# A change to a kernel

A Trainium2 kernel in raw Bass. Each change is traced through the code before it is run; then its result is given, and at the end why.

## The inputs

From the reference program:

~~~python
kernel_name = 'mk_gps_d1_gnn_r16_95bb1b'
~~~

The reference program's inputs, by name, type and shape:

~~~text
x: float32 [3125, 256]
src: int32 [100000]
dst: int32 [100000]
edge_attr_16: float32 [100000, 16]
L0_gnn_W_l: float32 [256, 256]
L0_gnn_b_l: float32 [256]
L0_gnn_W_r: float32 [256, 256]
L0_gnn_b_r: float32 [256]
L0_gnn_W_e: float32 [256, 16]
L0_gnn_att: float32 [4, 64]
L0_gnn_bias: float32 [256]
L0_mix_Wq: float32 [4, 256, 256]
L0_mix_Wk: float32 [4, 256, 256]
L0_mix_Wv: float32 [4, 256, 256]
L0_mix_Wo: float32 [4, 256, 256]
L0_mix_bo: float32 [4, 256]
L0_mix_ln1_g: float32 [4, 256]
L0_mix_ln1_b: float32 [4, 256]
L0_mix_W1: float32 [4, 256, 1024]
L0_mix_b1: float32 [4, 1024]
L0_mix_W2: float32 [4, 1024, 256]
L0_mix_b2: float32 [4, 256]
L0_mix_ln2_g: float32 [4, 256]
L0_mix_ln2_b: float32 [4, 256]
L0_ffn_Wr: float32 [256, 8]
L0_ffn_W1s: float32 [256, 1024]
L0_ffn_b1s: float32 [1024]
L0_ffn_W2s: float32 [1024, 256]
L0_ffn_b2s: float32 [256]
L0_ffn_W1p: float32 [8, 256, 1024]
L0_ffn_b1p: float32 [8, 1024]
L0_ffn_W2p: float32 [8, 1024, 256]
L0_ffn_b2p: float32 [8, 256]
~~~

## The kernel

This version passes the check below. Parts that the changes do not touch are left out, as marked.

~~~python
from contextlib import ExitStack
import numpy as np
import concourse.bass as bass
from concourse import mybir
F32 = mybir.dt.float32
I32 = mybir.dt.int32
U32 = mybir.dt.uint32
ALU = mybir.AluOpType
ACT = mybir.ActivationFunctionType
AX = mybir.AxisListType
N, D = 3125, 256
P = 125
# ... lines 13 to 20 left out
EXPERTS = 8
E, ED = 100000, 16
TE = 128
# ... lines 24 to 31 left out
IG = 4
BSTEPS = 7
BI = IG * BSTEPS
# ... lines 35 to 38 left out
STEPS = NB * BSTEPS
RING = 2 * BSTEPS
ROUNDS = STEPS // RING
CH = -(-IG * STEPS // 128)
ITEMS = 128 * CH
RI = IG * RING
STAGED = RI * (ROUNDS + 2)
ZSLOTS = NT * D // (IG * GD)
EARLY = 4
LTS = BSTEPS
# ... lines 49 to 75 left out
def layer_norm(v, s, tag, n, src, dst, st, mv, ve, rstd):
    v.sem_inc(s[tag + "_seen"], 1)
# ... lines 78 to 81 left out
def norm_scales(v, s, tag, n, st, mv, ve):
    v.wait_ge(s[tag + "_stats"], GT * n + GT)
    v.sem_inc(s[tag + "_seen"], 1)
# ... lines 85 to 110 left out
def row(x, g, j):
    return x[:, g * GT + j, :] if isinstance(g, int) else x[:, bass.ds(g * GT + j, 1), :].rearrange("p a d -> p (a d)")
def picked(a, l):
    if isinstance(l, int):
        return a[l]
    return a[bass.ds(l, 1)].rearrange("a b c -> (a b) c" if len(a.shape) == 3 else "a b -> (a b)")
def mixer(nc, s, XS, KK, ident, w, x, xn_d, sums_d, xx_d, ln1, scale0, HT, wide, kept, next_w, next_wr, next_b1):
    with ExitStack() as c:
# ... lines 119 to 180 left out
        def _(sp):
# ... lines 182 to 196 left out
            sp.sem_inc(s["m_ln1_w"], 32)
# ... lines 198 to 219 left out
        def _(p):
# ... lines 221 to 227 left out
            def group(a, g):
                return a[:, g * GT:(g + 1) * GT, :] if isinstance(g, int) else a[:, bass.ds(g * GT, GT), :]
            def parts_of(g):
                rows = slice(g * GN, (g + 1) * GN) if isinstance(g, int) else bass.ds(g * GN, GN)
# ... lines 232 to 234 left out
            def summed(g, n):
                p.wait_ge(s["m_parts"], 48 * n + 48)
                p.sem_inc(s["m_seen"], 1)
# ... lines 238 to 241 left out
                p.sem_inc(s["m_seen"], 1)
# ... lines 243 to 246 left out
            def next_parts(g):
                p.wait_ge(s["m_xx"], 16 * g)
                p.sem_inc(s["m_seen"], 1)
# ... lines 250 to 283 left out
        def _(pe):
            def cols(g, j):
                return slice((g * GT + j) * P, (g * GT + j + 1) * P) if isinstance(g, int) else bass.ds((g * GT + j) * P, P)
# ... lines 287 to 504 left out
        def _(v):
# ... lines 506 to 519 left out
            def group_cols(g):
                return lambda k: HT[:, k, g * GN:(g + 1) * GN] if isinstance(g, int) else HT[:, k, bass.ds(g * GN, GN)]
# ... lines 522 to 552 left out
            def add_rows(l, g, base, parity, n):
                v.wait_ge(s["m_biased"], 2 * NG * l + n + 1)
                v.sem_inc(s["m_bias_seen"], 1)
                added(l, g, base, parity, range(GT))
            def biased(l, g, which):
                x = XS[:, g * GT:(g + 1) * GT, :] if isinstance(g, int) else XS[:, bass.ds(g * GT, GT), :]
# ... lines 559 to 564 left out
            def added_with_stats(l, g, base, parity, n):
                v.wait_ge(s["m_biased"], 2 * NG * l + n + 1)
                v.sem_inc(s["m_bias_seen"], 1)
                for j in range(GT + 1):
                    if j < GT:
                        added(l, g, base, parity, (j,))
                    if j:
                        v.wait_ge(s["m_o_out"], PER_O * l + base + j + 2)
                        v.sem_inc(s["m_ln_seen"], 1)
# ... lines 574 to 577 left out
            for name, k in (("m_t_out", 1), ("m_o_out", 2), ("m_gelu", 2)):
                v.sem_inc(s[name], k)
            for g in range(2):
                if g:
                    v.wait_ge(s["m_ln_out"], GT)
                    v.sem_inc(s["m_ln_out"], GT)
# ... lines 584 to 588 left out
            v.sem_inc(s["m_ln_out"], 2 * GT)
            v.wait_ge(s["m_first_out"], 2 * GT)
            v.sem_inc(s["m_ln_out"], 2 * GT)
            def ln1_out(l, g, ln=ln1):
                out_transposed(PER_T * l + FILL_LN1[g], group_cols(g), ln)
            def layer(l, last):
                def q_out(g):
                    out_transposed(PER_T * l + FILL_Q[g], group_cols(g))
                def k_less(g):
                    if g == 0:
                        v.wait_ge(s["m_kmax_rows"], l + 1)
                        v.sem_inc(s["m_k_seen"], 1)
# ... lines 601 to 657 left out
                v.sem_inc(s["m_bias_seen"], 1)
# ... lines 659 to 715 left out
def graph_attention(nc, s, zone, XS, ident, x, xn_d, g, sums_d, scratch, ln1, ln1_of, scale0):
    key_d, dl_d, eat_d, ea_d, xl_d, wl_d, tl_d, breaks_d, any_d = (scratch[n] for n in ("key", "dl", "eat", "ea", "xl", "wl", "tl", "breaks", "any"))
    by_head = lambda a: a.rearrange("p (h d) -> p h d", h=GH)
    with ExitStack() as keep:
# ... lines 720 to 722 left out
        SRCX = kept("g_srcx", [TE, ITEMS], I32)
        DLX = kept("g_dlx", [TE, ITEMS])
        WP = kept("g_wp", [1, ITEMS // IG], I32)
# ... lines 726 to 728 left out
        with ExitStack() as c:
# ... lines 730 to 765 left out
            wf = sb("i_wf", [1, ITEMS // IG, 2])
# ... lines 767 to 866 left out
            def _(p):
# ... lines 868 to 887 left out
                for k in range(CH):
                    at = bass.IndirectOffsetOnAxis(ap=tile_i[:, k:k + 1], axis=0)
                    p.indirect_dma_start(out=src_i[:, k, :], out_offset=None, in_=g["src"], in_offset=at).then_inc(s["i_src" if k else "i_src0"], 16)
                    p.indirect_dma_start(out=dst_i[:, k, :], out_offset=None, in_=g["dst"], in_offset=at).then_inc(s["i_dst"], 16)
# ... lines 892 to 894 left out
                    elif k == 1:
                        at = bass.IndirectOffsetOnAxis(ap=tile_i[:, 0:1], axis=0)
                        p.indirect_dma_start(out=eaT[:, :], out_offset=None, in_=g["eaT"], in_offset=at).then_inc(s["i_ea"], 16)
                        p.indirect_dma_start(out=ea[:, :], out_offset=None, in_=g["ea"], in_offset=at).then_inc(s["i_ea"], 16)
# ... lines 899 to 913 left out
                for n in range(IG * EARLY):
                    p.indirect_dma_start(out=zone[:, n * GD:(n + 1) * GD], out_offset=None, in_=xl_d,
                                         in_offset=bass.IndirectOffsetOnAxis(ap=SRCX[:, n:n + 1], axis=0)).then_inc(s["g_early"], 16)
                p.wait_ge(s["g_early"], 16 * IG * EARLY)
# ... lines 918 to 1084 left out
                        v.wait_ge(s["i_inside"], 1)
                        v.scalar_tensor_tensor(out=ok[:, 0, :, :], in0=dl[:, :, :], scalar=0.0, in1=ok[:, 1, :, :], op0=ALU.is_ge, op1=ALU.mult).then_inc(s["i_inside"], 1)
                    elif w == 5:
                        v.wait_ge(s["i_inside"], 2)
                        v.tensor_tensor(ok[:, 0, :, :], ok[:, 0, :, :], dst_f[:, :, :], ALU.mult).then_inc(s["i_key"], 1)
                    elif w == FLAGS:
                        v.wait_ge(s["i_beside"], 32)
                    if 1 <= w - TURNS < CH:
                        rows_turned(w - TURNS)
                    if FLAGS <= w < FLAGS + 2:
                        b = beside[w - FLAGS]
                        v.tensor_tensor(b, b, ok[:, 0, :, :], ALU.not_equal).then_inc(s["i_unlike"], 1)
                    elif FLAGS + 2 <= w < FLAGS + 4:
                        n = w - FLAGS - 2
                        v.wait_ge(s["i_unlike"], n + 1)
                        v.tensor_scalar(beside[n], beside[n], LOW, None, ALU.mult).then_inc(s["i_breaks"], 1)
                    elif FLAGS + 4 <= w < FLAGS + 6:
                        n = w - FLAGS - 4
                        v.wait_ge(s["i_breaks"], n + 1)
                        v.tensor_reduce(anyb[:, n, :], beside[n], AX.X, ALU.min).then_inc(s["i_any"], 1)
                for w in range(NW):
                    v.wait_ge(s["p_lr"], NW + w + 1)
                    v.tensor_tensor(XRW[0:WN, w, :], pP[0:WN, w % 4, 0:GD], blr[:, 1, :], ALU.add).then_inc(s["p_xr"], 1)
                    between(w)
                v.wait_ge(s["i_any_turned"], 1)
                v.tensor_copy(anyT[:, :], pN[0:2 * CH, 0:128]).then_inc(s["i_anyT"], 1)
        with ExitStack() as mid:
            ACC = mid.enter_context(nc.sbuf_tensor("g_acc", [WN, NW, MW], F32))
            with ExitStack() as c:
                def sb(name, shape, dt=F32):
                    return c.enter_context(nc.sbuf_tensor(name, shape, dt))
                ring = sb("a_g", [TE, RING - ZSLOTS, IG, GD])
                LT = sb("a_lt", [128, LTS, IG, TE])
                DB = sb("a_db", [WN, 2, IG, TE])
                IX = sb("a_ix", [TE, 2, BI], I32)
                R = sb("a_r", [TE, IG, GD])
                AX_ = sb("a_alpha", [TE, 2, GH, BP])
                BR = sb("c_breaks", [CP, 2, 2, TE])
                ANY = sb("c_any", [1, 2, 2, GH, BP])
                FB = sb("c_fb", [CP, 2, TE])
                PC = sb("c_pc", [CP, 2, TE])
                ST = sb("c_state", [1, 2, 2, CP + 1])
                IN = sb("c_init", [CP, 2])
                PCX = sb("c_pcx", [TE, 2, BI, GH, 2])
                fade = sb("c_fade", [1, GH])
                one = sb("c_one", [1, 1])
                low = sb("c_low", [1, GH])
                minus = sb("c_minus", [1, GH])
                M = sb("b_m", [TE, 2, IG, MW])
                OH = sb("b_oh", [TE, 2, IG, WN])
                TIX = sb("a_tix", [RI, 1], I32)
                STG = sb("a_stage", [RI, 2, ED * TE])
                node = sb("a_node", [128, 1])
                nodes = sb("b_nodes", [TE, WN])
                pS = c.enter_context(nc.psum_tensor("a_pS", [128, IG, 512], F32))
                pM = c.enter_context(nc.psum_tensor("b_pM", [128, 2, 512], F32))
                pA = c.enter_context(nc.psum_tensor("c_pA", [128, 512], F32))
                pY = c.enter_context(nc.psum_tensor("c_pY", [128, 512], F32))
                block = c.enter_context(nc.Block())
                TILES_AT, GATHER_AT, STORE_AT = 0, 2, 5
                def by_item(row):
                    return row.rearrange("p (h i) -> p h i", h=GH)
                def gathered(k):
                    if k < ZSLOTS:
                        return zone[:, k * IG * GD:(k + 1) * IG * GD].rearrange("p (i d) -> p i d", i=IG)
                    return ring[:, k - ZSLOTS, :, :]
                def rounds(eng, slot):
                    for t in range(RING):
                        slot(0, 0, t)
                    with nc.Fori(1, ROUNDS, engines=[eng.engine], head_slot={eng.engine: 0}) as i:
                        base = eng.snap(RING * i)
                        for t in range(RING):
                            slot(i, base, t)
                def tail(slot):
                    for t in range(ADD):
                        slot(ROUNDS, STEPS, t)
                def wait(eng, name, base, c):
                    if not isinstance(base, int) or base + c > 0:
                        eng.wait_ge(s[name], base + c)
                def exists(base, t, k):
                    return not isinstance(base, int) or 0 <= base + t + k < STEPS
                def at_start(i):
                    return isinstance(i, int) and i == 0
                def rows_landed(i, t):
                    return 64 * i if t < EARLY else 64 * i + 64
                def chain_of(i, t):
                    tau = t % BSTEPS
                    if not isinstance(i, int):
                        return tau, t // BSTEPS == 0, 2 * i if t // BSTEPS == 0 else 2 * i + 1
                    n = 2 * i + t // BSTEPS
                    return (tau, t // BSTEPS == 0, n) if 1 <= n <= NB else (None, None, None)
                def four(base, c):
                    at = IG * (base + c)
                    return slice(at, at + IG) if isinstance(at, int) else bass.ds(at, IG)
                @block.sync
                def _(sp):
                    def sources(i, par, batch):
                        at = batch * BI
                        at = slice(at, at + BI) if isinstance(at, int) else bass.ds(at, BI)
                        sp.dma_start(IX[:, par, :], SRCX[:, at]).then_inc(s[f"a_ix{par}"], 16)
                    def nodes_of(base, c, k):
                        sp.dma_start(DB[:, k, :, :], dl_d[four(base, c), :].rearrange("i e -> (i e)").unsqueeze(0).broadcast_to([WN, IG * TE])
                                     .rearrange("p (i e) -> p i e", i=IG)).then_inc(s[f"a_db{k}"], 16)
                    def attributes_of(base, c, k):
                        sp.dma_start(LT[WN:128, k, :, :], eat_d[four(base, c), :].rearrange("i (c e) -> c i e", c=ED)).then_inc(s[f"a_eat{k}"], 16)
                    def breaks_of(batch, par):
                        at = batch * BI
                        at = slice(at, at + BI) if isinstance(at, int) else bass.ds(at, BI)
                        for h in range(GH):
                            sp.dma_start(BR[h * BP:h * BP + BI, par, :, :], breaks_d[at, :].rearrange("i (n e) -> i n e", n=2)).then_inc(s[f"c_breaks{par}"], 16)
                        for n in range(2):
                            sp.dma_start(ANY[0:1, par, n, :, 1 - n:1 - n + BI],
                                         any_d[n:n + 1, at].unsqueeze(1).broadcast_to([1, GH, BI])).then_inc(s[f"c_breaks{par}"], 16)
                    nodes_of(0, 0, 0)
                    attributes_of(0, 0, 0)
                    sources(0, 0, 0)
                    nodes_of(0, 1, 1)
                    for k in range(1, 4):
                        attributes_of(0, k, k)
                    nodes_ahead, attributes_ahead = 3, 4
                    sp.wait_ge(s["a_const"], 7)
                    def staged(i):
                        at = RI * i + 2 * RI
                        return slice(at, at + RI) if isinstance(at, int) else bass.ds(at, RI)
                    def slot(i, base, t):
                        if exists(base, t, 0) and t == TILES_AT:
                            wait(sp, "s_gathered", 32 * i, 0)
                            sp.dma_start(TIX[:, :], tl_d[staged(i)].unsqueeze(1)).then_inc(s["s_tiles"], 16)
                        elif exists(base, t, 0) and t == STORE_AT:
                            sp.wait_ge(s["s_gathered"], 32 * i + 32)
                            sp.dma_start(eat_d[staged(i), :], STG[:, 0, :]).then_inc(s["s_staged"], 16)
                            sp.dma_start(ea_d[staged(i), :], STG[:, 1, :]).then_inc(s["s_staged"], 16)
                        elif exists(base, t, 0) and t == RING - attributes_ahead:
                            wait(sp, "s_staged", 32 * i, 0)
                        if exists(base, t, 0):
                            if t % BSTEPS == 0:
                                wait(sp, "a_scored1", base, t)
                                sources(i, 1 - t // BSTEPS, 2 * i + t // BSTEPS + 1)
                            wait(sp, "a_onehot", base, t + 1)
                            nodes_of(base, t + 2, t % 2)
                            wait(sp, "a_scored1", base, t - 2)
                            attributes_of(base, t + attributes_ahead, (t + attributes_ahead) % LTS)
                            if t % BSTEPS == 2:
                                breaks_of(2 * i + t // BSTEPS, t // BSTEPS)
                        if exists(base, t, -WEIGH):
                            wait(sp, "b_summed1", base, t - WEIGH - 1)
                            sp.dma_start(M[:, t % 2, :, EA0:EA0 + ED], ea_d[four(base, t - WEIGH), :].rearrange("i (e c) -> e i c", c=ED)).then_inc(s[f"b_ea{t % 2}"], 16)
                    rounds(sp, slot)
                    tail(slot)
                    sp.wait_ge(s["s_staged"], 32 * ROUNDS)
                    for k in range(2):
                        sp.wait_ge(s[f"a_db{k}"], 16 * (STEPS // 2 + 1))
                        sp.wait_ge(s[f"a_ix{k}"], 16 * (NB // 2 + 1 - k))
                    for k in range(LTS):
                        sp.wait_ge(s[f"a_eat{k}"], 16 * (STEPS // LTS + (k < attributes_ahead)))
                @block.gpsimd
# ... lines 1241 to 1246 stand in the diff
                            wait(p, "s_staged", 32 * i, 0)
                            p.sem_inc(s["a_seen"], 1)
                            for n, a in enumerate((g["eaT"], g["ea"])):
                                p.indirect_dma_start(out=STG[:, n, :], out_offset=None, in_=a,
                                                     in_offset=bass.IndirectOffsetOnAxis(ap=TIX[:, 0:1], axis=0)).then_inc(s["s_gathered"], 16)
                        if t % BSTEPS == 0:
                            p.wait_ge(s[f"a_ix{t // BSTEPS}"], 16 * i + 16)
                            p.sem_inc(s["a_seen"], 1)
                        if at_start(i) and t < EARLY:
                            return
                        wait(p, "b_weighed", base, t + 1 - RING)
                        p.sem_inc(s["a_seen"], 1)
                        for j in range(IG):
                            n = IG * (t % BSTEPS) + j
# ... lines 1261 to 1266 stand in the diff
                @block.tensor
                def _(pe):
                    def slot(i, base, t):
                        scoring, summing = exists(base, t, 0), exists(base, t, -SUM)
                        tau, odd, n = chain_of(i, t)
                        par = 1 if odd else 0
                        lt = LT[:, t % LTS, :, :]
                        def window_rows(h, ws):
                            return XRW[:, bass.ds(ws[h], 1), :].rearrange("p a d -> p (a d)")
                        def scores_of_first(ws):
                            wait(pe, "a_gated0", base, t)
                            for j in (0, 1):
                                o = pS[0:TE, j, 0:GD]
                                pe.matmul(o, lt[:, j, :], window_rows(0, ws), start=True, stop=False)
                                ins = pe.matmul(o, ident[:, :], gathered(t)[:, j, :], start=False, stop=True)
                            ins.then_inc(s["a_scored0"], 1)
                        def scores_of_second(ws):
                            wait(pe, "a_filled", base, t + 1)
                            for j in (2, 3):
                                ins = pe.matmul(pS[0:TE, j, 0:GD], lt[:, j, :], window_rows(1, ws), start=False, stop=True, skip_group_check=True)
                            ins.then_inc(s["a_scored1"], 1)
                        def sums(h):
                            b = (t - SUM) % 2
                            wait(pe, f"b_added{h}", base, t - SUM)
                            for j in (2 * h, 2 * h + 1):
                                ins = pe.matmul(pM[0:WN, h, 0:MW], OH[:, b, j, :], M[:, b, j, :], start=(j == 2 * h), stop=(j == 2 * h + 1))
                            ins.then_inc(s[f"b_summed{h}"], 1)
                        if scoring:
                            both = pe.value_load(WP[0:1, (slice(base + t, base + t + 1) if isinstance(base, int) else bass.ds(base + t, 1))],
                                                 min_val=0, max_val=1023)
                            ws = [pe.snap(both & 31).with_bounds(min_val=0, max_val=NW - 1), pe.snap(both >> 5).with_bounds(min_val=0, max_val=NW - 1)]
                            wait(pe, "a_onehot", base, t + 1)
                            pe.wait_ge(s[f"a_eat{t % LTS}"], 32 * i + 16 * (t // LTS) + 16)
                            if not (at_start(i) and t < EARLY):
                                pe.wait_ge(s[f"a_g{t}"], rows_landed(i, t))
                            scores_of_first(ws)
                        if tau == 0:
                            wait(pe, "a_alpha", base, t)
                            pe.transpose(pA[0:CP, 0:TE], AX_[:, par, :, :].rearrange("p h i -> p (h i)"), ident[:, :]).then_inc(s["c_turned"], 1)
                        elif tau == 3:
                            pe.wait_ge(s["c_p"], n)
                            pe.wait_ge(s["c_cl"], n)
                            for d in range(2):
                                ins = pe.transpose(pY[0:TE, 256 + d * CP:256 + (d + 1) * CP], PC[:, d, :], ident[0:CP, 0:CP])
                            ins.then_inc(s["c_back"], 1)
                        if scoring:
                            scores_of_second(ws)
                        if tau == 1:
                            pe.wait_ge(s["c_rowscan"], n)
                            for d in range(2):
                                ins = pe.matmul(pY[0:CP, 240 + d:241 + d], ST[0:1, par, d, d:d + CP], one[:, :], start=True, stop=True)
                            ins.then_inc(s["c_cols"], 1)
                        if summing:
                            ts = (t - SUM) % RING
                            wait(pe, "b_weighed", base, t - SUM + 1)
                            if i is ROUNDS and t - 1 < WEIGH:
                                pe.wait_ge(s["b_shared"], t)
                            wait(pe, "b_onehot", base, t - SUM + 1)
                            pe.wait_ge(s[f"b_ea{(t - SUM) % 2}"], 112 * (i if t >= SUM else i - 1) + 16 * (ts // 2) + 16)
                            sums(0)
                        if tau == 0:
                            pe.wait_ge(s["c_scan"], n)
                            wait(pe, "c_pcx", n, -1)
                            rows = [by_item(pY[0:1, d * CP:(d + 1) * CP]) for d in range(2)]
                            eye = by_item(ident[0:CP, 0:CP])[:, :, 0:BI]
                            pe.matmul(rows[0][:, :, 1:], FB[:, 0, TE - 1:TE], eye, start=True, stop=True)
                            pe.matmul(rows[0][:, :, 0], one[:, :], by_item(ST[0:1, 1 - par, 0, 0:CP])[:, :, BI], start=True, stop=True)
                            pe.matmul(rows[1][:, :, BI], one[:, :], low[:, :], start=True, stop=True)
                            pe.matmul(rows[1][:, :, 0:BI], FB[:, 1, 0:1], eye, start=True, stop=True).then_inc(s["c_rows"], 1)
                        if summing:
                            sums(1)
                        if tau == 2:
                            pe.wait_ge(s["c_diff"], n)
                            pe.matmul(pA[0:1, 0:GH], FB[:, 0, 0:1], by_item(ident[0:CP, 0:CP])[:, :, 0], start=True, stop=True).then_inc(s["c_new"], 1)
                        elif tau == 4:
                            pe.wait_ge(s["c_fade"], n)
                            row = OH[0:1, (t - SUM) % 2, 0, :]
                            pe.matmul(pA[0:WN, 0:GH], row, fade[:, :], start=True, stop=False)
                            pe.matmul(pA[0:WN, 0:GH], row, minus[:, :], start=False, stop=True).then_inc(s["c_scale"], 1)
                    for j in (2, 3):
                        ins = pe.matmul(pS[0:TE, j, 0:GD], ident[:, :], XRW[:, 0, :], start=True, stop=True)
                    ins.then_inc(s["a_opened"], 1)
                    pe.wait_ge(s["a_const"], 7)
                    rounds(pe, slot)
                    tail(slot)
                @block.scalar
                def _(a):
                    def slot(i, base, t):
                        tau, odd, n = chain_of(i, t)
                        par = 1 if odd else 0
                        if exists(base, t, 0):
                            if not (at_start(i) and t < EARLY):
                                a.wait_ge(s[f"a_g{t}"], rows_landed(i, t))
                            wait(a, "a_gated1", base, t)
                            a.activation(pS[0:TE, 2:4, 0:GD], gathered(t)[:, 2:4, :], ACT.Copy).then_inc(s["a_filled"], 1)
                        if tau == 3:
                            a.wait_ge(s["c_back"], n)
                            a.activation(PCX[:, par, :, :, :].rearrange("p i h d -> p d h i"),
                                         pY[0:TE, 256:256 + 2 * CP].rearrange("p (d h i) -> p d h i", d=2, h=GH)[:, :, :, 0:BI], ACT.Copy).then_inc(s["c_pcx"], 1)
                            a.wait_ge(s["c_pcx"], n)
                        elif tau == 4:
                            a.wait_ge(s["c_less"], n)
                            a.activation(fade[:, :], fade[:, :], ACT.Exp).then_inc(s["c_fade"], 1)
                        if exists(base, t, -WEIGH):
                            ts = (t - WEIGH) % RING
                            of, m = PCX[:, ts // BSTEPS, :, :, :], M[:, t % 2, :, :]
                            first = IG * (ts % BSTEPS)
                            wait(a, "b_summed1", base, t - WEIGH - 1)
                            a.activation(m[:, :, 0:GD].rearrange("p i (h d) -> p i h d", h=GH)[:, :, :, HD:GW], of[:, first:first + IG, :, :], ACT.Copy)
                            for j in range(IG if exists(base, t, 0) else IG // 2):
                                for h in range(GH):
                                    part = slice(h * GW, h * GW + HD)
                                    ins = a.activation(m[:, j, part], gathered(ts)[:, j, part], ACT.Copy, scale=of[:, first + j, h, 0:1])
                            ins.then_inc(s["b_weighed"], 1)
                        if tau == 2:
                            a.wait_ge(s["c_diff"], n)
                            a.activation(PC[:, 0, :], FB[:, 1, :], ACT.Exp).then_inc(s["c_p"], 1)
                    a.wait_ge(s["a_opened"], 1)
                    rounds(a, slot)
                    tail(slot)
                @block.vector
                def _(v):
                    v.memset(M[:, :, :, MW - 1:MW], 1.0).then_inc(s["a_const"], 1)
                    v.memset(ST[:, :, :, :], LOW)
                    v.memset(AX_[:, :, :, :], 0.0)
                    v.memset(BR[:, :, :, :], 0.0)
                    v.memset(ANY[:, :, :, :, :], LOW).then_inc(s["a_const"], 1)
                    v.memset(one[:, :], 1.0).then_inc(s["a_const"], 1)
                    v.memset(low[:, :], LOW).then_inc(s["a_const"], 1)
                    v.memset(minus[:, :], -1.0).then_inc(s["a_const"], 1)
                    v.wait_ge(s["a_const"], 7)
                    flat = ACC[:, :, :].rearrange("p w m -> p (w m)")
                    CLEARED = (2, 3, 4, 5, 6, 9, 10)
                    CLEAR_W = NW // len(CLEARED)
                    def onehot(i, t):
                        k = t % 2
                        v.wait_ge(s[f"a_db{k}"], 112 * i + 16 * (t // 2) + 16)
                        v.tensor_scalar(LT[0:WN, t % LTS, :, :], DB[:, k, :, :], node[0:WN, 0:1], None, ALU.is_equal).then_inc(s["a_onehot"], 1)
                    def slot(i, base, t):
                        scoring, adding, weighing = exists(base, t, 0), exists(base, t, -ADD), exists(base, t, -WEIGH)
                        tau, odd, n = chain_of(i, t)
                        par = 1 if odd else 0
                        scores = pA[0:CP, 0:TE]
                        def gate(h):
                            wait(v, f"a_scored{h}", base, t + 1)
                            v.scalar_tensor_tensor(out=R[:, 2 * h:2 * h + 2, :], in0=pS[0:TE, 2 * h:2 * h + 2, 0:GD], scalar=0.0,
                                                   in1=attx[:, :].unsqueeze(1).broadcast_to([TE, 2, GD]), op0=ALU.max, op1=ALU.mult).then_inc(s[f"a_gated{h}"], 1)
                        def add(h, at):
                            wait(v, f"b_summed{h}", base, t - ADD + 1)
                            wait(v, f"b_added{1 - h}", base, t - ADD + h)
                            w = flat[:, bass.ds(at[h].with_bounds(min_val=0, max_val=(NW - 1) * MW), MW)]
                            v.tensor_tensor(w, w, pM[0:WN, h, 0:MW], ALU.add).then_inc(s[f"b_added{h}"], 1)
                        if adding:
                            q = base + (t - ADD)
                            both = v.value_load(WP[0:1, (slice(q, q + 1) if isinstance(q, int) else bass.ds(q, 1))], min_val=0, max_val=1023)
                            at = [v.snap((both & 31) * MW), v.snap((both >> 5) * MW)]
                        if tau == 5:
                            v.wait_ge(s["c_scale"], n)
                            wait(v, "b_added1", base, t - ADD)
                            w = flat[:, bass.ds(at[0].with_bounds(min_val=0, max_val=(NW - 1) * MW), GD)].rearrange("p (h d) -> p h d", h=GH)[:, :, 0:HD + 1]
                            v.scalar_tensor_tensor(out=w, in0=pA[0:WN, 0:GH].unsqueeze(2).broadcast_to([WN, GH, HD + 1]), scalar=1.0,
                                                   in1=w, op0=ALU.add, op1=ALU.mult).then_inc(s["c_faded"], 1)
                            if not scoring:
                                v.wait_ge(s["c_faded"], n)
                        if at_start(i) and t in CLEARED:
                            at_w = CLEAR_W * CLEARED.index(t)
                            v.memset(ACC[:, at_w:at_w + CLEAR_W, :], 0.0).then_inc(s["b_zeroed"], 1)
                        elif at_start(i) and t == ADD:
                            v.wait_ge(s["b_zeroed"], len(CLEARED))
                        if scoring and tau == 5:
                            onehot(i + (t + 1) // RING, (t + 1) % RING)
                            v.wait_ge(s["c_faded"], n)
                        if adding:
                            add(0, at)
                        if scoring and tau != 5:
                            onehot(i + (t + 1) // RING, (t + 1) % RING)
# ... lines 1443 to 1460 left out
                        if weighing and not scoring:
                            ts = (t - WEIGH) % RING
                            first = IG * (ts % BSTEPS) + 2
                            v.wait_ge(s["c_pcx"], (STEPS + t - WEIGH) // BSTEPS + 1)
                            wait(v, "b_summed1", base, t - WEIGH - 1)
                            heads_of = lambda r: r.rearrange("p i (h d) -> p i h d", h=GH)[:, :, :, 0:HD]
                            v.tensor_tensor(heads_of(M[:, t % 2, 2:4, 0:GD]), heads_of(gathered(ts)[:, 2:4, :]),
                                            PCX[:, ts // BSTEPS, first:first + 2, :, 0:1].broadcast_to([TE, 2, GH, HD]), ALU.mult).then_inc(s["b_shared"], 1)
                        if weighing:
                            wait(v, "b_summed1", base, t - WEIGH - 1)
                            v.tensor_tensor(OH[:, t % 2, :, :], nodes[:, :].unsqueeze(1).broadcast_to([TE, IG, WN]),
                                            DLX[:, four(base, t - WEIGH)].unsqueeze(2).broadcast_to([TE, IG, WN]), ALU.is_equal).then_inc(s["b_onehot"], 1)
                        if tau == 1:
# ... lines 1474 to 1476 left out
                            v.sem_inc(s["c_seen"], 1)
# ... lines 1478 to 1485 left out
                        if scoring:
                            wait(v, "a_gated1", base, t + 1)
                            i0 = IG * (t % BSTEPS)
                            v.tensor_reduce(AX_[:, t // BSTEPS, :, i0:i0 + IG].rearrange("p h i -> p i h"), R[:, :, :].rearrange("p i (h d) -> p i h d", h=GH),
# ... lines 1490 to 1674 left out
def experts(nc, s, XS, NR, ident, w, out, nr_d, y_d, HT, wide, kept, wr, b1):
    with ExitStack() as c:
# ... lines 1677 to 1722 left out
        before = room[:, :].rearrange("p (b e) -> p b e", e=EXPERTS)
# ... lines 1724 to 1747 left out
        def landed(b, h):
            if not isinstance(b, int):
                return 16 * b + (32 if h == 0 else 16)
            return 16 * sum(len(tiles_in(a)) for a in range(h, b + 1, 2))
# ... lines 1752 to 1769 left out
        def _(sp):
# ... lines 1771 to 1773 left out
            def free(G):
                sp.wait_ge(s["f_gelu"], FC * G - FC + 4)
                sp.sem_inc(s["f_seen"], 1)
            def load_b2(b, h):
                e = sp.value_load(table[0:1, 0, (slice(b, b + 1) if isinstance(b, int) else bass.ds(b, 1))], min_val=0, max_val=EXPERTS - 1)
                sp.wait_ge(s["f_drained"], 2 * (FIRST + b))
                sp.sem_inc(s["f_seen"], 1)
# ... lines 1781 to 1786 left out
            def load_w1(b, h):
                e = sp.value_load(table[0:1, 0, (slice(b, b + 1) if isinstance(b, int) else bass.ds(b, 1))], min_val=0, max_val=EXPERTS - 1)
# ... lines 1789 to 1800 left out
            for h in range(2):
                sp.wait_ge(s[f"f_y{h}"], landed(BLOCKS - 2 + h, h))
# ... lines 1803 to 1819 left out
        def _(p):
# ... lines 1821 to 1842 left out
            def fetch(b, h):
                p.wait_ge(s["f_xgt"], b + 1)
                for r, c in enumerate(tiles_in(b)):
                    p.indirect_dma_start(out=XG[:, h, r, :], out_offset=None, in_=rows_of,
                                         in_offset=bass.IndirectOffsetOnAxis(ap=get[:, c:c + 1], axis=0)).then_inc(s[f"f_xg{h}"], 16)
            def store(b, h):
                for r, c in enumerate(tiles_in(b)):
                    p.wait_ge(s["f_drained"], 2 * (FIRST + b) + (4 if single(b) else 3 + r))
                    p.indirect_dma_start(out=y_d, out_offset=bass.IndirectOffsetOnAxis(ap=put[:, c:c + 1], axis=0),
                                         in_=Y[:, h, r, :], in_offset=None).then_inc(s[f"f_y{h}"], 16)
# ... lines 1853 to 1858 left out
            for h in range(2):
                p.wait_ge(s[f"f_y{h}"], landed(BLOCKS - 2 + h, h))
        @block.tensor
        def _(pe):
# ... lines 1863 to 1909 left out
            def rows_block(b, h):
                e8 = pe.value_load(table[0:1, 1, (slice(b, b + 1) if isinstance(b, int) else bass.ds(b, 1))],
                                   min_val=0, max_val=(EXPERTS - 1) * FC)
                rows(FIRST + b, h, 1 if single(b) else 2, 128, lambda f: w2[:, bass.ds(e8 + f, 1), :].rearrange("p a d -> p (a d)"),
                     2 if single(b) else 1)
            def turn(b, h):
                pe.wait_ge(s["f_xgt"], b + 1)
                pe.wait_ge(s[f"f_xg{h}"], landed(b, h))
# ... lines 1918 to 1987 left out
        def _(v):
# ... lines 1989 to 1993 left out
            v.sem_inc(s["f_gelu"], 4)
            v.sem_inc(s["f_drained"], 2)
            v.sem_inc(s["f_xgt"], 2)
# ... lines 1997 to 2067 left out
            then(v.tensor_tensor(before[:, :, :], nbi[:, :].unsqueeze(1).broadcast_to([P, BLOCKS, EXPERTS]),
                                 bnum[:, :].unsqueeze(2).broadcast_to([P, BLOCKS, EXPERTS]), ALU.is_le))
            v.tensor_scalar(left[:, :], jnum[:, :], spill[:, 0:1], None, ALU.subtract)
            then(v.tensor_reduce(eb[:, 0, :], before[:, :, :], AX.X, ALU.add))
# ... lines 2072 to 2119 left out
            def block_rows(b, h):
                if not isinstance(b, int) or b >= 2:
                    v.wait_ge(s[f"f_y{h}"], landed(b - 2, h))
# ... lines 2123 to 2240 left out
~~~

## The check

Each version is built for the chip and then run in the instruction-level simulator with its race detector on. The run must end, and the outputs must be finite and agree with the reference within bounds. A version can fail by a data race, a semaphore race, a deadlock, NaN or inf, wrong values, a read of memory that it has not written, or a refusal by the build. The simulator fills memory that was never written with NaN and refuses most reads of bytes that still belong to an earlier tile. The race detector takes semaphore waits and drains, with what follows from them, as order. Queue order serves between TensorE's matmuls and transposes, except in the row-tile case below; on another engine it does not order a compute instruction's write after an earlier compute instruction's read, whatever the distance. It also counts as data races, when nothing orders them, two engines on one PSUM bank and 32-partition quadrant, reads included; two matmuls from different row tiles of one tiling mode into one bank and quadrant; and two Pool instructions in which different Q7 cores both read or both write the same 16 partitions, the cores being counted from each operand's start partition. A wait on an engine's compute instruction covers its earlier compute instructions. Most reads of SBUF or PSUM bytes last written under another tensor's name are refused, padding included.

## Change 1, to the kernel above

~~~diff
--- before.py
+++ after.py
@@ -1241,6 +1241,16 @@
                 def _(p):
                     p.iota(node[:, :], pattern=[[0, 1]], base=0, channel_multiplier=1, allow_small_or_imprecise_dtypes=True).then_inc(s["a_const"], 1)
                     p.iota(nodes[:, :], pattern=[[1, WN]], base=0, channel_multiplier=0, allow_small_or_imprecise_dtypes=True).then_inc(s["a_const"], 1)
+                    def two_back_landed(i, t, j):
+                        if j >= 2:
+                            step, before, k = t, rows_landed(i, t) - 64, j - 2
+                        else:
+                            if at_start(i) and t <= EARLY:
+                                return
+                            step, k = (t - 1) % RING, j + 2
+                            before = rows_landed(i if t else i - 1, step) - 64
+                        p.wait_ge(s[f"a_g{step}"], before + 16 * (k + 1))
+                        p.sem_inc(s["a_seen"], 1)
                     def slot(i, base, t):
                         if t == GATHER_AT:
                             p.wait_ge(s["s_tiles"], 16 * i + 16)
@@ -1261,6 +1271,7 @@
                             if j % 2 == 0:
                                 wait(p, f"a_scored{j // 2}", base, t + 1 - AHEAD)
                                 p.sem_inc(s["a_seen"], 1)
+                            two_back_landed(i, t, j)
                             p.indirect_dma_start(out=gathered(t)[:, j, :], out_offset=None, in_=xl_d,
                                                  in_offset=bass.IndirectOffsetOnAxis(ap=IX[:, t // BSTEPS, n:n + 1], axis=0)).then_inc(s[f"a_g{t}"], 16)
                     rounds(p, slot)
~~~

### Trace

1. Hunk 1 adds `two_back_landed(i, t, j)` to the GpSimd block. It computes a step, a base count `before` and an index `k`, waits on `a_g{step}` at `before + 16 * (k + 1)`, then adds 1 to `a_seen`. Hunk 2 calls it in `slot` before each row gather, the gather that adds 16 to `a_g{t}`. No buffer, bank, tag or shape changes.

2. Are the base counts right? Slots with t < 4 return early in round 0, because EARLY = 4 and those rows were gathered before this block. So `a_g0` to `a_g3` hold 64*(i-1) when round i begins, and `a_g4` to `a_g13` hold 64*i. `rows_landed(i, t) - 64` gives 64*i - 64 for t < 4 and 64*i for t >= 4. Both agree.

3. The `j < 2` arm looks at the previous step.
   - Round 0, t = 4 returns, since step 3 issued no gather in this block.
   - Round 0, t = 5, j = 0: step = 4, before = 0, k = 2, target 48.
   - Round 0, t = 5, j = 1: k = 3, target 64.
   - Round 1, t = 0: step = 13, `rows_landed(0, 13) - 64` = 0, targets 48 and 64, which round 0's four gathers supply.
   - Middle round i, t = 4: step = 3, before = 64*i - 64, targets 64*i - 16 and 64*i. Step 3 of round i ends at 64*i.
   - Last slot, t = 13 of round ROUNDS-1: step = 12, before = 64*(ROUNDS-1), targets before+48 and before+64. Both are reached.

4. Can a wait block for ever? Each target counts only gathers already issued by this same queue. At t = 4, j = 2 the target is 16 and 32 will arrive; at j = 3 the target is 32 and 48 will arrive. A gather in flight needs nothing from a later instruction of this block. The order of the loop rules out a deadlock: the wait stands before the gather of index j, and asks for the gather two back, which is already issued.

5. Which increments can meet each wait? Take round 0, t = 4, the first gathering slot.
   - j = 0: `wait(p, "a_scored0", ...)`, the helper returns, and gather 0 is issued with +16 on `a_g4`.
   - j = 1: the helper returns again, and gather 1 is issued with +16 on `a_g4`.
   - j = 2: the `a_scored1` wait, then `p.wait_ge(s["a_g4"], 0 + 16)`.

   Gathers 0 and 1 are both outstanding on one semaphore, and nothing between them waited on gather 0. Is gather 0 ordered before gather 1 by being first in the queue? The Trainium skill's page on DMA says a DMA's 16 is made of separate +1 writes from engines that finish independently, and that two DMAs in flight on one semaphore can satisfy a partial threshold with the later one's increments. So 16 may be, for instance, ten from gather 0 and six from gather 1. The wait does not identify gather 0.

6. Does some other wait order them? The `a_scored1` wait at j = 2 asks for the count t + 1 - AHEAD, and the definition of AHEAD is left out. The printed scorer of step 4 waits on `rows_landed(0, 4)` = 64, which needs all four gathers, so it cannot have run by j = 2. `b_weighed` concerns the slot's previous use and likewise says nothing about gather 0 of this step. The suspicion stays open and stands as a fault.

7. The same at the other places. At j = 3 the target is before+32 with gather 2 also issued, so its increments can help fill the count. At j = 0 of t = 5 the target is 48 on `a_g4` with all four gathers issued, so gather 3 can fill it. Only j = 1, with target before+64, takes the whole group and is unambiguous. The ambiguity repeats in every later round: in round i, t = 4, j = 2 asks for 64*i + 16 while gathers 0 and 1 are both out.

8. Do the data suffer? Each gather writes a different `gathered(t)[:, j, :]`, and the tensor and scalar engines still wait on `rows_landed(i, t)`, the full 64. The old waits on `a_scored` and `b_weighed` remain. No read is freed early, so values and memory order stay as before. The extra `a_seen` increments meet no wait in the printed lines.

9. Legality: `(t - 1) % RING` is a Python integer from 0 to 13, so `a_g{step}` names a semaphore that the gathers use. `i - 1` occurs for t = 0 with the loop value i >= 1, the same kind of expression that `rows_landed` and the tensor block's `b_ea` wait form. No operand is added.

10. Weighing: the counts are reachable and the buffers stay ordered. The added partial waits on a semaphore shared by several gathers in flight are the fault, first met at round 0, t = 4, j = 2, on `a_g4` >= 16. It follows from the program and not from a lucky schedule, since no printed wait separates gathers 0 and 1. The forecast is a semaphore race report.

Verdict before the run: it fails with a semaphore race (chance of passing: 7 in 100).

### Result

The version failed with a semaphore race.

~~~text
SemaphoreRace: Pool (I-1544) waits for semaphore $186 a_g4 >= 16, which can be met by Pool (I-1537) (incremented it to 16) and also by Pool (I-1540) (incremented it to 32): on hardware the wait may pass after either.
~~~

## Trying a fix

Step 5 found this: Pool's wait I-1544, `a_g4` >= 16, stands behind gathers I-1537 and I-1540, either able to supply 16. Step 7's counts of 32 and 48 share the slip. Each wait must count every gather issued on its semaphore; waiting before each pair still guarantees two-back landing.

~~~diff
--- before.py
+++ after.py
@@ -1243,10 +1243,12 @@
                     p.iota(nodes[:, :], pattern=[[1, WN]], base=0, channel_multiplier=0, allow_small_or_imprecise_dtypes=True).then_inc(s["a_const"], 1)
                     def two_back_landed(i, t, j):
+                        if j % 2:
+                            return
                         if j >= 2:
-                            step, before, k = t, rows_landed(i, t) - 64, j - 2
+                            step, before, k = t, rows_landed(i, t) - 64, j - 1
                         else:
                             if at_start(i) and t <= EARLY:
                                 return
-                            step, k = (t - 1) % RING, j + 2
+                            step, k = (t - 1) % RING, j + 3
                             before = rows_landed(i if t else i - 1, step) - 64
                         p.wait_ge(s[f"a_g{step}"], before + 16 * (k + 1))
~~~

At j = 2 the target becomes before + 32, with exactly gathers 0 and 1 issued; at j = 0 it becomes before + 64 on the previous step. Both count the whole group, and later increments come after the wait in Pool's queue. Odd gathers rely on the wait before their pair. All targets are reachable without later Pool work, so a deadlock is unlikely. The remaining risk is a hidden fault in the left-out lines. Chance of passing: 93 in 100.

The patched version passed the check.

The run confirms that counting every gather already issued on the semaphore clears the report; it was not run on a chip. The patch cures the fault and keeps at most two row gathers in flight. It orders more than two-back landing needs: the gather of j = 2 also waits for that of j = 1, and the next step's first for that of j = 3, so those overlaps are given up. The early return and the two new indices were not tested apart.

## Why change 1 failed

A gather's increment that a wait did not count is safe only if it is ordered after the wait or after the increments counted. Before the change, the printed waits on these semaphores asked for the whole group of 64.

On a chip the wait could pass early, but it guards no data: the tensor and scalar engines still waited for `rows_landed`, and the vector engine's reads in the tail wait for the scalar engine's `c_pcx`, which comes after its own such waits. Only the pacing of gathers would loosen (not run).

The trace in hindsight. The forecast was right, and step 5 decided it: the message gives the wait and counts that the step derived. The targets of step 3 recount correctly. Step 6 leans on AHEAD, whose definition is left out; the report bears out that no such wait ordered the two gathers. Step 8's claim that data stay ordered is supported by the consumers' full waits, though the failing run does not test it. The message did not reach the further ambiguous waits of step 7.

To carry over. When a change adds a wait for part of a group of DMAs that share a semaphore, check whether a DMA that the count leaves out is already issued on that semaphore without being ordered after the counted ones have landed. If so, the partial count does not tell which DMA landed. Give each DMA in flight its own semaphore, let the wait count every DMA that can be issued on it before the wait passes, or order the later DMA after the wait or after the increments counted.
